# Decoder layer: differential self-attention, cross-attention, shared and routed expert feed-forward

A Trainium2 kernel in raw Bass, and a series of changes to it. Each change is traced through the code, then its result is given.

The kernel runs five hand-written engine programs over 16 batches of 128 tokens, ordered by named semaphores. Self-attention splits queries and keys into three bf16 parts, stores them in `qk_parts`, and SP fetches them back into three rotating buffers `Qp[u]` and `Kp[u]`; `Kp` keeps rows of ones that multiply the negated maxima which `put_max` places in `Qp`. Each of the 32 steps takes its maximum, then exponentiates, multiplies by `Vp` (values plus columns of ones for the denominator) and combines the results. Cross-attention and a shared expert follow. For the routed experts GpSimd scatters token rows into `x_slots`, the 128-row tiles are processed, and GpSimd gathers the results from `y_slots` into `back_to`, where VectorE adds them to `X`.

## The inputs

The reference program's inputs, by name, type and shape:

~~~text
x: float32 [16, 128, 256]
ctx_1024: float32 [16, 128, 256]
L0_attn_W_qkv: float32 [256, 768]
L0_attn_W_proj: float32 [256, 256]
L0_attn_b_proj: float32 [256]
L0_attn_lambda_q1: float32 [8]
L0_attn_lambda_k1: float32 [8]
L0_attn_lambda_q2: float32 [8]
L0_attn_lambda_k2: float32 [8]
L0_attn_subln_w: float32 [16]
L0_xattn_Wq: float32 [256, 256]
L0_xattn_bq: float32 [256]
L0_xattn_Wk: float32 [256, 256]
L0_xattn_bk: float32 [256]
L0_xattn_Wv: float32 [256, 256]
L0_xattn_bv: float32 [256]
L0_xattn_Wf: float32 [256, 256]
L0_xattn_bf: float32 [256]
L0_ffn_router_w: float32 [256, 16]
L0_ffn_expert_bias: float32 [16]
L0_ffn_shared_w1: float32 [1, 256, 1024]
L0_ffn_shared_w2: float32 [1, 256, 1024]
L0_ffn_shared_w3: float32 [1, 1024, 256]
L0_ffn_routed_w1: float32 [16, 256, 256]
L0_ffn_routed_w2: float32 [16, 256, 256]
L0_ffn_routed_w3: float32 [16, 256, 256]
~~~

## The kernel

This version passes the check below. Parts that the changes do not touch are left out, as marked.

~~~python
from contextlib import ExitStack
import numpy as np
import concourse.bass as bass
from concourse import mybir
ALU = mybir.AluOpType
ACT = mybir.ActivationFunctionType
F32 = mybir.dt.float32
BF16 = mybir.dt.bfloat16
I32 = mybir.dt.int32
U32 = mybir.dt.uint32
AX_X = mybir.AxisListType.X
ds = bass.ds
P = 128
NB, D = 16, 256
T = NB * P
KT = D // P
H, HD = 16, 8
VD = 2 * HD
VP = 32
LAMBDA_INIT = 0.8 - 0.6 * float(np.exp(-0.3 * 12))
EPS = 1e-5
FLT_MAX = float(np.finfo(np.float32).max)
SQ_MAX = (FLT_MAX / VD) ** 0.5 * (1 - 2.0 ** -20)
SUM_MAX = FLT_MAX / VD ** 2
TEMPERATURE = 8.0
NE, RH, SH = 16, 256, 1024
NT = (2 * T + NE * (P - 1)) // P
ZT, EL = 4, 4
CB = 4
NC = NB // CB
CT = CB * P
PAIRS = [(0, 0), (1, 1), (0, 2), (1, 0), (2, 0), (0, 1)]
Q_RUNS = [(0, 0, 2), (2, 0, 3), (5, 0, 1)]
K_RUNS = [(0, 0, 3), (3, 0, 1), (4, 0, 2)]
HU = H // 2
MU = 2 * HU
MG = P // 2
PIECES = len(Q_RUNS) + len(K_RUNS)
FETCHES = 2 * PIECES
STORES = 3
UNITS, LEAD = 3, 3
STEPS = 2 * NB
CS = 2 * CB
KQ = len(PAIRS) * HD
KM = KQ + 3
FS = SH // P
TURN_AT = {2: 1, 3: 9}
VALUES_AT = {2: 8, 3: 16}
CTX_AT = {0: 17, 1: 22, 2: 27}
OUT_AT = {0: 20, 1: 25, 2: 30}
WEIGHTS_AT = 14
LIFT_AT = 7
class Own:
    def __init__(self, eng, sem):
        self.eng, self.sem, self.n = eng, sem, 0
    def mark(self, ins):
        ins.then_inc(self.sem, 1)
        self.n += 1
    def settle(self):
        self.eng.wait_ge(self.sem, self.n)
def decoder_layer(nc, x, ctx_1024, W_qkv, W_proj, b_proj, lq1, lk1, lq2, lk2, subln_w,
                  Wq, bq, Wk, bk, Wv, bv, Wf, bf, router_w, expert_bias,
                  sw1, sw2, sw3, rw1, rw2, rw3, out, qk_parts, x_slots, y_slots):
    es = ExitStack()
    with es:
        def sem(name):
            return es.enter_context(nc.semaphore(name))
        ps = es.enter_context(nc.psum_tensor("ps", [P, 8, 512], F32))
        arena = es.enter_context(nc.sbuf_tensor("arena", [P, 53200], F32))
        BASE = 16512
        def at(offset, name, shape, dt=F32):
            return nc.alloc_sbuf_tensor_at(name, shape, dt, offset=BASE + offset)
        class Shelf:
            def __init__(self, offset, end):
                self.offset, self.end = offset, end
            def put(self, name, shape, dt=F32):
                size = int(np.prod(shape[1:])) * (2 if dt is BF16 else 4)
                tile = at(self.offset, name, shape, dt)
                self.offset += -(-size // 32) * 32
                assert self.offset <= self.end, (name, self.offset, self.end)
                return tile
        X = at(0, "X", [P, NB, D])
# ... lines 83 to 120 left out
        OT = steps_.put("OT", [P, 2, 512])
# ... lines 122 to 131 left out
        A_T = at(139264, "A_T", [P, KT, D])
        M_T = at(141312, "M_T", [P, KT, D])
# ... lines 134 to 142 left out
        U = at(160768, "U", [P, NB, D])
# ... lines 144 to 150 left out
        XN = at(110592, "XN", [P, NB, D])
# ... lines 152 to 183 left out
        V = Own(nc.vector, sem("vector_order"))
        G = Own(nc.gpsimd, sem("gpsimd_order"))
# ... lines 186 to 189 left out
        filled, ident_made, identb_made = sem("filled"), sem("ident_made"), sem("identb_made")
        mpart_cleared, k_ones, v_ones = sem("mpart_cleared"), sem("k_ones"), sem("v_ones")
        wqk_put = sem("wqk_put")
        qk_made, firsts, rests, seconds, thirds = (sem(n) for n in ("qk_made", "firsts", "rests", "seconds", "thirds"))
        v_made, vt_put, parts_stored = sem("v_made"), sem("vt_put"), sem("parts_stored")
        packed = [sem(f"packed{u}") for u in range(UNITS)]
        scored, maxed, chained, parted, m_turned, m_copied = (
            sem(n) for n in ("scored", "maxed", "chained", "parted", "max_turned", "max_copied"))
# ... lines 198 to 201 left out
            sem(n) for n in ("lifted", "wf_turned", "wf_put", "a_made", "a_put", "b_made", "b_put", "m_made", "m_put"))
        lam_summed, lam_exped, lam_made, wp_made = (sem(n) for n in ("lam_summed", "lam_exped", "lam_made", "wp_made"))
        o_clipped, o_squared, o_summed, bp_added, o_normed, o_made = (
            sem(n) for n in ("o_clipped", "o_squared", "o_summed", "bp_added", "o_normed", "o_made"))
        ctx_turned, cT_put, keys_made, kT_put, vals_made, u_put = (
            sem(n) for n in ("ctx_turned", "cT_put", "keys_made", "kT_put", "vals_made", "u_put"))
        x_added, ctx_added, s_made, nm_made, p_exped, p_turned, pT_put = (
            sem(n) for n in ("x_added", "ctx_added", "s_made", "nm_made", "p_exped", "p_turned", "pT_put"))
        f_made, fo_put, gelued, x_done = (sem(n) for n in ("f_made", "fo_put", "gelued", "x_done"))
        zeroed = sem("x_slots_zeroed")
        logits_made, logits_put, sigmoided = sem("logits_made"), sem("logits_put"), sem("sigmoided")
        gates_in, ups_made, silued, gated, down_made, shared_added = (
            sem(n) for n in ("gates_in", "ups_made", "silued", "gated", "down_made", "shared_added"))
        router_consts, chosen_both, ranked, slotted, experts_known = (
            sem(n) for n in ("router_consts", "chosen_both", "ranked", "slotted", "experts_known"))
        scattered = sem("scattered")
        fetched = [sem(f"fetched{p}") for p in range(2)]
        stored = [sem(f"stored{p}") for p in range(2)]
        r_turned, xt_put, r_raised, r_acted, r_gated, r_flipped, ht_put, r_lowered, y_put = (
            sem(n) for n in ("r_turned", "xt_put", "r_raised", "r_acted", "r_gated", "r_flipped", "ht_put", "r_lowered",
                             "y_put"))
        gathered = [sem(f"gathered{c}") for c in range(NC)]
        routed_added, out_stored = sem("routed_added"), sem("out_stored")
        LATER = 16 * (3 + 2 + 4 + 16 + 4)
        def rows(t, c):
            return t[:, c * CB:(c + 1) * CB, :]
        def batch(s):
            return s // CS * CB + s % CB
        def parts_of(q, part_):
            return mpart[:, q, 0:6 * HU].rearrange("p (m i a h) -> p i a m h", m=2, i=3, a=2)[:, part_, :, :, :]
        def attn_of(c):
            return Ob[:, c * CB:(c + 1) * CB, :, :, :, :].rearrange("p b a k i d -> p (b a k i) d")
        def wide(v):
            return v[:, :].unsqueeze(1).to_broadcast([P, NB, NE])
        def per_token(v):
            return v.unsqueeze(2).to_broadcast([P, NB, NE])
        def flat(v):
            return v[:, :, :].rearrange("p j e -> p (j e)")
        def qk_bank(c, f):
            return f if c < 2 else 6 + f % 2
        def tensor_program():
            t = nc.tensor
            def turn(N, n, bank, tile):
                for j in range(CB):
                    t.wait_ge(N.normed, CB * n + j + 1)
                    for k in range(KT):
                        lo = (j % 2 * KT + k) * P
                        r = t.transpose(ps[:, bank + j // 2, lo:lo + P], tile[:, j, k * P:(k + 1) * P], ident[:, :])
                    if j % 2:
                        r.then_inc(N.turned, 1)
# ... lines 252 to 274 left out
            def scores(s, a):
                u, lo, n = s // CB % UNITS, s % CB * P, 2 * s + a
                if a == 0:
                    t.wait_ge(packed[u], 16 * FETCHES * (s // CB // UNITS + 1))
                if n:
                    t.wait_ge(maxed, n)
# ... lines 281 to 286 left out
            def turn_max(s):
                t.wait_ge(parted, s + 1)
                if s:
                    t.wait_ge(m_copied, s)
                t.transpose(ps[:, 5, 0:P // 2].bitcast(BF16), mpart[:, s % 4, :], identb[:, :]).then_inc(m_turned, 1)
# ... lines 292 to 341 left out
            def multiply_m():
                t.wait_ge(a_put, 1)
                for k in range(KT):
                    for e in range(KT):
                        r = t.matmul(ps[:, 7, k * D:(k + 1) * D], Wraw[:, 2, e, k * P:(k + 1) * P], WfT[:, e, :],
                                     start=(e == 0), stop=(e == KT - 1))
                r.then_inc(m_made, 1)
            def turn_context(c, bank):
# ... lines 350 to 354 left out
                else:
                    t.wait_ge(maxed, 2 * STEPS)
                for j in range(CB):
                    for k in range(KT):
# ... lines 359 to 362 left out
            def project_keys(c, e, bank):
                t.wait_ge(cT_put, 2 * (c + 1))
                if c == NC - 1:
                    t.wait_ge(exped, 2 * STEPS)
                for k in range(KT):
                    r = t.matmul(ps[:, bank, :], A_T[:, k, e * P:(e + 1) * P], cT[:, k, :],
                                 start=(k == 0), stop=(k == KT - 1))
                r.then_inc(keys_made, 1)
# ... lines 371 to 425 left out
            def route_logits(c):
                t.wait_ge(norm3.put, 2 * (c + 1))
                for j in range(CB):
                    for k in range(KT):
                        r = t.matmul(ps[:, 4, j * NE:(j + 1) * NE], xT3[c][:, k, j * P:(j + 1) * P], Wr[:, k, :],
                                     start=(k == 0), stop=(k == KT - 1))
                r.then_inc(logits_made, 1)
# ... lines 433 to 459 left out
            def turn_p(c):
                t.wait_ge(p_exped, c + 1)
                for j in range(CB):
                    r = t.transpose(ps[:, 7, j * P:(j + 1) * P], pr_[:, j, :], ident[:, :])
                r.then_inc(p_turned, 1)
# ... lines 465 to 498 left out
            def lower(n):
# ... lines 500 to 507 left out
                r.then_inc(r_lowered, 1)
            t.wait_ge(ident_made, 1)
            for c in range(2):
                turn(norm, c, 4, xn)
# ... lines 512 to 539 left out
            pv(STEPS - 1, 1)
            t.wait_ge(o_turned, STEPS)
            turn(norm, NC, 4, xn)
            turn_context(NC - 1, 0)
# ... lines 544 to 606 left out
            t.matmul(ps[:, 6, 0:NB * NE], ones[:, :], before[:, 0:NB, :].rearrange("p b e -> p (b e)"),
                     start=False, stop=True)
            t.matmul(ps[:, 7, 0:NE], ones[:, :], before[:, NB, :], start=True, stop=True).then_inc(ranked, 1)
            for f in (6, 7):
                up(1, f)
# ... lines 612 to 640 left out
        def vector_program():
            v = nc.vector
            def stats(N, n, c):
# ... lines 644 to 649 left out
                r.then_inc(N.stated, 1)
            def normalize(N, n, c, tile):
                v.wait_ge(N.scaled, n + 1)
                if n:
                    v.wait_ge(N.turned, 2 * n)
                for j in range(CB):
                    v.tensor_scalar(tile[:, j, :], X[:, c * CB + j, :], N.mv[:, j, 0:1], N.y[:, j:j + 1],
                                    ALU.subtract, ALU.mult).then_inc(N.normed, 1)
            def step(ins):
                V.mark(ins)
                V.settle()
# ... lines 661 to 670 left out
            def subtract_first(c, f):
                n = 4 * c + f
                v.wait_ge(firsts, n + 1)
                if n >= 2:
                    v.wait_ge(thirds, n - 1)
                v.tensor_tensor(rest[:, f % 2, :], ps[:, qk_bank(c, f), :], part[:, 0, f, :], ALU.subtract).then_inc(rests, 1)
# ... lines 677 to 686 left out
            def max_of(s, a):
                if a == 0 and s >= 4:
                    v.wait_ge(parted, s - 3)
                v.wait_ge(scored, 2 * s + a + 1)
                v.tensor_reduce(nmax[:, s % 4, a, :, :], ps[:, 0:2, :].rearrange("p m (h t) -> p m h t", h=4),
                                AX_X, ALU.max, negate=True).then_inc(maxed, 1)
            def turn_o(s):
                v.wait_ge(pv_done, 2 * s + 2)
                if s >= 2:
                    v.wait_ge(combined, s - 1)
                v.transpose(OT[:, s % 2, :], ps[:, 4, :]).then_inc(o_turned, 1)
            def invert(s):
                v.wait_ge(o_turned, s + 1)
                v.reciprocal(rden[:, s % 2, :, :],
                             OT[:, s % 2, :].rearrange("p (a k d) -> p a k d", a=4, k=4)[:, :, :, VD]).then_inc(inverted, 1)
            def prepare_weights():
                v.wait_ge(later_in, LATER)
# ... lines 704 to 714 left out
                V.settle()
                v.tensor_scalar(neg_lam[:, :], lw[:, 4:5], -LAMBDA_INIT, None, ALU.add).then_inc(lam_made, 1)
            def lift_queries():
                V.mark(v.tensor_reduce(lift[:, :], Wraw[:, 0, :, :], AX_X, ALU.add))
# ... lines 719 to 727 left out
            def put_biases():
                v.wait_ge(b_made, 1)
                v.tensor_copy(kb_c[:, :], ps[:, 6, 0:KT]).then_inc(b_put, 1)
                v.tensor_tensor(bf_b[:, :], ps[:, 6, D:2 * D], bf_b[:, :], ALU.add).then_inc(b_put, 1)
# ... lines 732 to 738 left out
            def root_o():
                inv_sqrt(yo_[:, :], va[:, :])
                step(v.tensor_tensor(yo_[:, :], yo_[:, :], fits[:, :], ALU.mult))
            def norm_o(c):
                step(v.tensor_tensor(attn_of(c), attn_of(c), yo_[:, :].unsqueeze(2).to_broadcast([P, 64, VD]), ALU.mult))
                if c >= 2:
                    v.wait_ge(o_made, 2 * (c - 1))
                v.transpose(oT[:, c % 2, :, :, :].rearrange("p b a t -> p (b a t)"),
                            attn_of(c).rearrange("p b d -> p (b d)")).then_inc(o_normed, 1)
            def add_o(c, bank):
                v.wait_ge(bp_added, c + 1)
                for i in range(2):
                    v.wait_ge(o_made, 2 * c + i + 1)
                    xi = X[:, c * CB + 2 * i:c * CB + 2 * i + 2, :]
                    v.tensor_tensor(xi, ps[:, bank + i, :].rearrange("p (j d) -> p j d", j=2), xi, ALU.add).then_inc(x_added, 1)
# ... lines 754 to 779 left out
            def max_cross(c):
                v.wait_ge(s_made, c + 1)
                V.mark(v.tensor_reduce(nm[:, :], ps[:, 6, :].rearrange("p (j t) -> p j t", j=CB), AX_X, ALU.max, negate=True))
                V.settle()
                v.tensor_scalar(nm[:, :], nm[:, :], 1.0 / TEMPERATURE, None, ALU.mult).then_inc(nm_made, 1)
            def put_logits(c):
                v.wait_ge(logits_made, c + 1)
                v.tensor_copy(score[:, c * CB:(c + 1) * CB, :].rearrange("p j e -> p (j e)"),
                              ps[:, 4, 0:CB * NE]).then_inc(logits_put, 1)
# ... lines 789 to 796 left out
            def add_cross(c):
                v.wait_ge(ctx_added, c + 1)
                for i in range(2):
                    v.wait_ge(gelued, 2 * c + i + 1)
                    xi = X[:, c * CB + 2 * i:c * CB + 2 * i + 2, :]
                    v.tensor_tensor(xi, xi, fo[:, 2 * i:2 * i + 2, :], ALU.add).then_inc(x_done, 1)
# ... lines 803 to 809 left out
            def add_shared(c, j):
                v.wait_ge(down_made, CB * c + j + 1)
                xj = X[:, c * CB + j, :]
                v.tensor_tensor(xj, ps[:, 2 + j % 2, 0:D], xj, ALU.add).then_inc(shared_added, 1)
            def choose(chosen):
                step(v.tensor_reduce(top[:, :], sel[:, :, :], AX_X, ALU.max))
                step(v.tensor_tensor(eq[:, :, :], sel[:, :, :], per_token(top[:, :]), ALU.is_equal))
                step(v.tensor_tensor(eq[:, :, :], eq[:, :, :], wide(back), ALU.mult))
                step(v.tensor_reduce(top[:, :], eq[:, :, :], AX_X, ALU.max))
                step(v.tensor_tensor(chosen[:, :, :], eq[:, :, :], per_token(top[:, :]), ALU.is_equal))
            def route():
# ... lines 821 to 866 left out
                step(v.tensor_reduce(tile_no[0:1, :], ended[0:1, :, :], AX_X, ALU.add))
                v.tensor_scalar(expert_of[0:1, :], tile_no[0:1, :], float(NE - 1), None, ALU.min).then_inc(experts_known, 1)
            def gate_routed(n):
                p = n % 2
                v.wait_ge(r_acted, n + 1)
                v.tensor_tensor(sa[:, p, :], sa[:, p, :], ps[:, 2 + p, RH:2 * RH], ALU.mult).then_inc(r_gated, 1)
            def put_y(n):
                p = n % 2
                v.wait_ge(r_lowered, n + 1)
                if n >= 2:
                    v.wait_ge(stored[p], 16 * (n // 2))
                v.tensor_copy(yo[:, p, :], ps[:, 6 + p, 0:D]).then_inc(y_put, 1)
            def add_routed(b):
                v.scalar_tensor_tensor(X[:, b, :], back_to[0][:, b, :], gate[:, 0, b:b + 1], X[:, b, :],
                                       ALU.mult, ALU.add).then_inc(routed_added, 1)
                v.wait_ge(routed_added, 2 * b + 1)
                v.scalar_tensor_tensor(X[:, b, :], back_to[1][:, b, :], gate[:, 1, b:b + 1], X[:, b, :],
                                       ALU.mult, ALU.add).then_inc(routed_added, 1)
            v.memset(zero[:, :], 0.0)
            v.memset(minus_half[:, :], -0.5).then_inc(filled, 1)
            v.wait_ge(ident_made, 1)
            v.tensor_copy(identb[:, :], ident[:, :]).then_inc(identb_made, 1)
            v.memset(mpart[:, :, :], 0.0).then_inc(mpart_cleared, 1)
            v.wait_ge(x_in[0], 16)
# ... lines 891 to 923 left out
            for c in range(NC):
# ... lines 925 to 960 left out
                if c == 3:
                    add_shared(0, 1)
                normalize(norm3, c, c, rows(XN, c))
            add_shared(0, 2)
            add_shared(0, 3)
# ... lines 966 to 972 left out
                gate_up(2, f)
            for j in range(CB):
                add_shared(2, j)
            v.wait_ge(experts_known, 1)
            gate_routed(0)
            gate_routed(1)
            for n in range(NT):
                if n + 2 < NT:
                    gate_routed(n + 2)
                put_y(n)
            for f in range(FS):
                gate_up(NC - 1, f)
                if f >= 3:
                    c = (f - 3) // 2
                    if f % 2:
                        v.wait_ge(gathered[c], 16 * 2 * CB)
                        v.wait_ge(shared_added, CB * (c + 1))
                    for j in range(2 * ((f - 3) % 2), 2 * ((f - 3) % 2) + 2):
                        add_routed(c * CB + j)
            for j in range(CB):
                add_shared(NC - 1, j)
                if j < 2:
                    if j == 0:
                        v.wait_ge(gathered[2], 16 * 2 * CB)
                        v.wait_ge(shared_added, CB * 3)
                        add_routed(2 * CB + 2)
                    else:
                        add_routed(2 * CB + 3)
            v.wait_ge(gathered[3], 16 * 2 * CB)
            for j in range(CB):
                v.wait_ge(shared_added, 3 * CB + j + 1)
                add_routed(3 * CB + j)
        def scalar_program():
            a = nc.scalar
            def put_turned(N, n, bank, tile, plus=0.0):
                for i in range(2):
                    a.wait_ge(N.turned, 2 * n + i + 1)
                    a.activation(tile[:, :, 2 * i * P:2 * (i + 1) * P].rearrange("p k (j t) -> p k j t", j=2),
                                 ps[:, bank + i, :].rearrange("p (j k t) -> p k j t", j=2, k=KT),
                                 ACT.Copy, bias=plus).then_inc(N.put, 1)
            def put_first(c, f):
                a.wait_ge(qk_made, 4 * c + f + 1)
                if c and f == 0:
                    a.wait_ge(parts_stored, 16 * STORES * c)
                a.activation(part[:, 0, f, :], ps[:, qk_bank(c, f), :], ACT.Copy).then_inc(firsts, 1)
            def put_second(c, f):
                a.wait_ge(rests, 4 * c + f + 1)
                a.activation(part[:, 1, f, :], rest[:, f % 2, :], ACT.Copy).then_inc(seconds, 1)
            def put_values(c, i):
                if c == 0 and i == 0:
                    a.wait_ge(v_ones, 1)
                if c >= 2:
                    a.wait_ge(pv_done, 2 * CS * (c - 1))
                a.wait_ge(v_made, 2 * c + i + 1)
                a.activation(Vp[:, c % 2, 2 * i:2 * i + 2, :, 0:VD],
                             ps[:, 6 + i, :].rearrange("p (j h d) -> p j h d", j=2, h=H), ACT.Copy).then_inc(vt_put, 1)
            def copy_max(s):
                a.wait_ge(m_turned, s + 1)
                if s >= 4:
                    a.wait_ge(m_put[s % 4], 32 * (s // 4))
                a.activation(mT[:, s % 4, :], ps[:, 5, 0:P // 2].bitcast(BF16), ACT.Copy).then_inc(m_copied, 1)
            def exp(s, a_):
                n = 4 * (s % 2) + 2 * a_
                a.wait_ge(s_done, 2 * s + a_ + 1)
                if s >= 2:
                    a.wait_ge(pv_done, 2 * (s - 2) + a_ + 1)
                a.activation(prob[:, n:n + 2, :], ps[:, 2:4, :], ACT.Exp, scale=HD ** -0.5).then_inc(exped, 1)
            def square_o(c):
                a.wait_ge(o_clipped, c + 1)
                a.activation(sq[:, :, :], sq[:, :, :], ACT.Square, scale=1.0 / VD).then_inc(o_squared, 1)
            def put_weights(tile, bank, made, put):
                a.wait_ge(made, 1)
                a.activation(tile[:, :, :], ps[:, bank, :].rearrange("p (k e) -> p k e", k=KT), ACT.Copy).then_inc(put, 1)
            def put_context(c, bank):
                for i in range(2):
                    a.wait_ge(ctx_turned, 2 * c + i + 1)
                    a.activation(cT[:, :, 2 * i * P:2 * (i + 1) * P].rearrange("p k (j t) -> p k j t", j=2),
                                 ps[:, bank + i, :].rearrange("p (j k t) -> p k j t", j=2, k=KT), ACT.Copy).then_inc(cT_put, 1)
            def put_keys(c, e, bank):
                a.wait_ge(keys_made, KT * c + e + 1)
                if c == 0 and e == 0:
                    a.wait_ge(parts_stored, 16 * STORES * NC)
                    a.wait_ge(thirds, 4 * NC)
                a.activation(kT[:, c, e, :], ps[:, bank, :], ACT.Identity, bias=kb_c[:, e:e + 1]).then_inc(kT_put, 1)
            def put_u(c, i, bank):
                a.wait_ge(vals_made, 2 * c + i + 1)
                a.wait_ge(o_normed, c + 1)
                a.activation(U[:, c * CB + 2 * i:c * CB + 2 * i + 2, :], ps[:, bank, :].rearrange("p (j d) -> p j d", j=2),
                             ACT.Copy).then_inc(u_put, 1)
            def between(s, a_):
                for c, s0 in TURN_AT.items():
# ... lines 1064 to 1093 left out
            def exp_cross(c):
                a.wait_ge(nm_made, c + 1)
                for j in range(CB):
                    r = a.activation(pr_[:, j, :], ps[:, 6, j * P:(j + 1) * P], ACT.Exp, scale=1.0 / TEMPERATURE,
                                     bias=nm[:, j:j + 1], accum_out=den[:, j:j + 1])
                r.then_inc(p_exped, 1)
            def put_p(c):
                a.wait_ge(p_turned, c + 1)
                a.activation(pT[:, :, :].rearrange("p b t -> p (b t)"), ps[:, 7, :], ACT.Copy).then_inc(pT_put, 1)
            def gelu(c):
                a.wait_ge(fo_put, CB * (c + 1))
                for i in range(2):
                    a.activation(fo[:, 2 * i:2 * i + 2, :], fo[:, 2 * i:2 * i + 2, :], ACT.Gelu).then_inc(gelued, 1)
            def silu_up(c, f):
                n = FS * c + f
                a.wait_ge(gates_in, n + 1)
                if n >= 2:
                    a.wait_ge(gated, n - 1)
                a.activation(sil[:, f % 2, :], ps[:, 0, :], ACT.Silu).then_inc(silued, 1)
            def put_x(n):
                p = n % 2
                a.wait_ge(r_turned, n + 1)
                if n >= 2:
                    a.wait_ge(r_raised, n - 1)
                a.activation(xt[:, p, :, :].rearrange("p k t -> p (k t)"), ps[:, p, 0:D], ACT.Copy).then_inc(xt_put, 1)
            def act_routed(n):
                p = n % 2
                a.wait_ge(r_raised, n + 1)
                if n >= 2:
                    a.wait_ge(r_flipped, n - 1)
                a.activation(sa[:, p, :], ps[:, 2 + p, 0:RH], ACT.Silu).then_inc(r_acted, 1)
            def put_h(n):
                p = n % 2
                a.wait_ge(r_flipped, n + 1)
                if n >= 2:
                    a.wait_ge(r_lowered, n - 1)
                a.activation(ht[:, p, :, :].rearrange("p k t -> p (k t)"), ps[:, 4 + p, 0:D], ACT.Copy).then_inc(ht_put, 1)
            def store_y(n):
                p = n % 2
                a.wait_ge(y_put, n + 1)
                a.dma_start(y_slots[n * P:(n + 1) * P, :], yo[:, p, :]).then_inc(stored[p], 16)
            for c in range(2):
                put_turned(norm, c, 4, xT)
                for f in range(4):
                    put_first(c, f)
                for i in range(2):
                    put_values(c, i)
            a.wait_ge(lam_summed, 1)
            a.activation(lw[:, 2:4], lw[:, 0:2], ACT.Exp).then_inc(lam_exped, 1)
            for s in range(LEAD - 1):
                copy_max(s)
            for s in range(STEPS):
                exp(s, 0)
                between(s, 0)
                exp(s, 1)
                if s + LEAD - 1 < STEPS:
                    copy_max(s + LEAD - 1)
                between(s, 1)
# ... lines 1152 to 1211 left out
        def gpsimd_program():
            g = nc.gpsimd
            def scale(N, n):
                g.wait_ge(N.stated, n + 1)
                g.tensor_scalar(N.y[:, :], N.mv[:, :, 1], EPS, None, ALU.add).then_inc(N.eps_added, 1)
                g.wait_ge(N.eps_added, n + 1)
                g.tensor_tensor(N.y[:, :], N.y[:, :], minus_half[:, :], ALU.pow).then_inc(N.scaled, 1)
            def add_bias(c):
                g.tensor_tensor(rows(X, c), rows(X, c), bp_b[:, :].unsqueeze(1).to_broadcast([P, CB, D]),
                                ALU.add).then_inc(bp_added, 1)
            def put_third(c, f):
                g.wait_ge(seconds, 4 * c + f + 1)
                if c and f == 0:
                    g.wait_ge(parts_stored, 16 * STORES * c)
                g.tensor_tensor(part[:, 2, f, :], rest[:, f % 2, :], part[:, 1, f, :], ALU.subtract).then_inc(thirds, 1)
# ... lines 1227 to 1238 left out
            def combine(s):
# ... lines 1240 to 1242 left out
                g.wait_ge(inverted, s + 1)
                g.tensor_scalar(rd[:, :, 1, :], rd[:, :, 1, :], neg_lam[:, 0:1], None, ALU.mult).then_inc(weighed, 1)
                g.wait_ge(weighed, 2 * s + 1)
                for m in range(2):
# ... lines 1247 to 1250 left out
                g.tensor_tensor(Ob[:, batch(s), half, :, :, :].rearrange("p k i d -> p i k d"),
                                o12[:, 0, :, :].rearrange("p i (k d) -> p i k d", d=VD),
                                o12[:, 1, :, :].rearrange("p i (k d) -> p i k d", d=VD), ALU.add).then_inc(combined, 1)
            def clip_o(c):
                g.wait_ge(combined, CS * (c + 1))
                if c:
                    g.wait_ge(o_summed, c)
                g.tensor_scalar(sq[:, :, :], attn_of(c), SQ_MAX * VD, -SQ_MAX * VD, ALU.min, ALU.max).then_inc(o_clipped, 1)
            def add_context(c):
                g.wait_ge(norm.normed, CB * (NC + c + 1))
                g.tensor_tensor(rows(X, c), rows(X, c), rows(Cx, c), ALU.add).then_inc(ctx_added, 1)
            def between(s):
                for c, s0 in TURN_AT.items():
                    if s == s0 - 2:
                        scale(norm, c)
                    if s0 < s - 1 <= s0 + 4:
                        put_third(c, s - s0 - 2)
                for c in range(NC - 1):
                    if s == CS * c + 9:
                        clip_o(c)
                if s == OUT_AT[0] + 2:
                    scale(norm, NC)
                if s in (11, 13, 16, 18):
                    add_bias((11, 13, 16, 18).index(s))
            G.mark(g.memset(ident[:, :], 0.0))
            G.settle()
            g.affine_select(out=ident[:, :], in_=ident[:, :], compare_op=ALU.not_equal, fill=1.0, base=0,
                            pattern=[[-1, P]], channel_multiplier=1).then_inc(ident_made, 1)
            g.memset(Kp[0][:, :, :], 1.0).then_inc(k_ones, 1)
            g.wait_ge(filled, 1)
            scale(norm, 0)
            g.memset(Vp[:, :, :, :, :], 1.0).then_inc(v_ones, 1)
            scale(norm, 1)
            for u in range(1, UNITS):
                g.memset(Kp[u][:, :, :], 1.0).then_inc(k_ones, 1)
            for f in range(4):
                put_third(0, f)
            scale(norm, 2)
            for f in range(4):
                put_third(1, f)
            g.wait_ge(mpart_cleared, 1)
            split_max(0)
            split_max(1)
            g.wait_ge(lam_made, 1)
            g.wait_ge(later_in, LATER)
            for s in range(STEPS):
                if s + LEAD - 1 < STEPS:
                    split_max(s + LEAD - 1)
                if s:
                    combine(s - 1)
                between(s)
            combine(STEPS - 1)
            clip_o(NC - 1)
            for c in range(NC):
                add_context(c)
                if c < NC - 1:
                    scale(norm, NC + c + 1)
                scale(norm3, c)
            g.iota(back[:, :], pattern=[[-1, NE]], base=NE, channel_multiplier=0, allow_small_or_imprecise_dtypes=True)
            g.iota(e_less[:, :, :], pattern=[[1, NE], [-1, NE]], base=0, channel_multiplier=0,
                   allow_small_or_imprecise_dtypes=True)
            g.iota(tile_no[:, :], pattern=[[1, NT]], base=0, channel_multiplier=0, allow_small_or_imprecise_dtypes=True)
            g.memset(ones[:, :], 1.0)
            G.mark(g.memset(earlier[:, :], 1.0))
            G.settle()
            g.affine_select(out=earlier[:, :], in_=earlier[:, :], compare_op=ALU.is_gt, fill=0.0, base=0,
                            pattern=[[1, P]], channel_multiplier=-1).then_inc(router_consts, 1)
            g.wait_ge(zeroed, 16 * -(-NT // ZT))
            g.wait_ge(slotted, 1)
            for i in range(2):
                for b in range(NB):
                    g.indirect_dma_start(
                        out=x_slots, out_offset=bass.IndirectOffsetOnAxis(ap=slot_i[:, i, b:b + 1].bitcast(U32), axis=0),
                        in_=XN[:, b, :], in_offset=None).then_inc(scattered, 16)
            g.wait_ge(stored[0], 16 * ((NT + 1) // 2))
            g.wait_ge(stored[1], 16 * (NT // 2))
            g.wait_ge(scattered, 16 * 2 * NB)
            for b in range(NB):
                for i in range(2):
                    g.indirect_dma_start(
                        out=back_to[i][:, b, :], out_offset=None, in_=y_slots,
                        in_offset=bass.IndirectOffsetOnAxis(ap=slot_i[:, i, b:b + 1].bitcast(U32), axis=0),
                    ).then_inc(gathered[b // CB], 16)
        def sync_program():
            q = nc.sync
            xv = x.rearrange("b p d -> p b d")
            ov = out.rearrange("b p d -> p b d")
            cv = ctx_1024.rearrange("b p d -> p b d")
            def later(dst, src):
                q.dma_start(dst, src).then_inc(later_in, 16)
            def row(w, n):
                return w.rearrange("(o n) -> o n", o=1).to_broadcast([P, n])
            def store_part(c, i):
                q.wait_ge((firsts, seconds, thirds)[i], 4 * (c + 1))
                q.dma_start(qk_parts[c, :, i, :, :, :].rearrange("f d m t -> (d m) f t"),
                            part[:, i, :, :]).then_inc(parts_stored, 16)
            def fetch(unit, pieces):
                c, half, u = unit // 2, unit % 2, unit % UNITS
                if unit < UNITS:
                    q.wait_ge(k_ones, unit + 1)
                else:
                    q.wait_ge(s_done, CS * (unit - UNITS + 1))
                q.wait_ge(parts_stored, 16 * STORES * (c + 1))
                for n, (tile, f, (r0, p0, np_)) in enumerate(
                        [(Qp[u], half, run) for run in Q_RUNS] + [(Kp[u], 2 + half, run) for run in K_RUNS]):
                    if n in pieces:
                        for m in range(2):
                            to = MG * m + r0 * HD
                            q.dma_start(tile[to:to + np_ * HD, :, :].rearrange("p h t -> p (h t)"),
                                        qk_parts[c, f, p0:p0 + np_, :, m * HU:(m + 1) * HU, :].rearrange(
                                            "q d h t -> (q d) (h t)")).then_inc(packed[u], 16)
            def put_max(s):
                u, lo = s // CB % UNITS, s % CB * P
                q.wait_ge(m_copied, s + 1)
                for m in range(2):
                    q.dma_start(Qp[u][MG * m + KQ:MG * m + KM, :, lo:lo + P],
                                mT[3 * HU * m:3 * HU * (m + 1), s % 4, :]).then_inc(m_put[s % 4], 16)
            def fetch_context(c):
                q.dma_start(rows(Cx, c), rows(cv, c)).then_inc(ctx_in[c], 16)
            def zero_slots(n):
                z = min(ZT, NT - n)
                q.dma_start(x_slots[n * P:(n + z) * P, :].rearrange("(n p) d -> p n d", p=P),
                            zero[:, :].unsqueeze(1).to_broadcast([P, z, D])).then_inc(zeroed, 16)
            def fetch_x(n):
                p = n % 2
                if n >= 2:
                    q.wait_ge(r_turned, n - 1)
                q.dma_start(xg[:, p, :], x_slots[n * P:(n + 1) * P, :]).then_inc(fetched[p], 16)
            def put_out(c):
                q.wait_ge(routed_added, 2 * CB * (c + 1))
                q.dma_start(rows(ov, c), rows(X, c)).then_inc(out_stored, 16)
# ... lines 1382 to 1396 left out
            for j in range(4):
                for i in range(2):
                    r0 = 32 * j + VD * i
                    later(Wp[r0:r0 + VD, :, :], W_proj.rearrange("(a i j d) n -> i j d a n", i=2, j=4, d=VD)[i, j])
                    later(sub_c[r0:r0 + VD, :], subln_w.rearrange("(d o) -> d o", o=1))
            for i, w in enumerate((Wq, Wk, Wv, Wf)):
                later(Wraw[:, i, :, :], w.rearrange("(e p) d -> p e d", p=P))
            for i in range(STORES):
                store_part(0, i)
            fetch(0, range(PIECES))
            for i in range(STORES):
                store_part(1, i)
            fetch(1, range(PIECES))
            for s in range(LEAD - 1):
                put_max(s)
            for s in range(STEPS):
                if s + LEAD - 1 < STEPS:
                    put_max(s + LEAD - 1)
                for c, s0 in TURN_AT.items():
                    if s == s0 + 5:
                        store_part(c, 0)
                    if s == s0 + 6:
                        store_part(c, 1)
                        store_part(c, 2)
                if s // CB + UNITS - 1 < STEPS // CB and s % CB:
                    fetch(s // CB + UNITS - 1, range(2 * (s % CB) - 2, 2 * (s % CB)))
                if s in (3, 7, 11, 15):
                    fetch_context(s // CB)
                if s == 23:
                    q.dma_start(Wr[:, :, :], router_w.rearrange("(k p) e -> p k e", p=P)).then_inc(router_in, 16)
                    q.dma_start(eb[:, :], row(expert_bias, NE)).then_inc(router_in, 16)
                if s == 25:
                    q.wait_ge(s_done, CS * 6)
                    q.dma_start(W1s[:, :, :], sw1[0].rearrange("(k p) f -> p k f", p=P)).then_inc(shared_in, 16)
                if s == 26:
                    q.dma_start(W2s[:, :, :], sw2[0].rearrange("(k p) f -> p k f", p=P)).then_inc(shared_in, 16)
                if s == 29:
                    q.wait_ge(s_done, CS * 7)
                    q.dma_start(W3s[:, :, :], sw3[0].rearrange("(f p) d -> p f d", p=P)).then_inc(shared_in, 16)
            for n in range(0, NT, ZT):
                zero_slots(n)
            q.wait_ge(x_done, 2 * NC)
            q.wait_ge(ctx_added, NC)
            for e in range(0, NE, EL):
                q.dma_start(W3[:, e:e + EL, :, :].rearrange("p e k d -> p (e k) d"),
                            rw3[e:e + EL].rearrange("e (k p) d -> p (e k) d", p=P)).then_inc(routed_in, 16)
            for e in range(0, NE, EL):
                if e == NE - EL:
                    q.wait_ge(experts_known, 1)
                for i, w in enumerate((rw1, rw2)):
                    q.dma_start(W12[:, e:e + EL, :, i * RH:(i + 1) * RH].rearrange("p e k f -> p (e k) f"),
                                w[e:e + EL].rearrange("e (k p) f -> p (e k) f", p=P)).then_inc(routed_in, 16)
            q.wait_ge(scattered, 16 * 2 * NB)
            for n in range(NT):
                fetch_x(n)
            for c in range(NC):
                put_out(c)
            q.wait_ge(out_stored, 16 * NC)
        tensor_program()
        vector_program()
        scalar_program()
        gpsimd_program()
        sync_program()
_INS = ['x', 'ctx_1024', 'L0_attn_W_qkv', 'L0_attn_W_proj', 'L0_attn_b_proj', 'L0_attn_lambda_q1',
        'L0_attn_lambda_k1', 'L0_attn_lambda_q2', 'L0_attn_lambda_k2', 'L0_attn_subln_w', 'L0_xattn_Wq',
        'L0_xattn_bq', 'L0_xattn_Wk', 'L0_xattn_bk', 'L0_xattn_Wv', 'L0_xattn_bv', 'L0_xattn_Wf', 'L0_xattn_bf',
        'L0_ffn_router_w', 'L0_ffn_expert_bias', 'L0_ffn_shared_w1', 'L0_ffn_shared_w2', 'L0_ffn_shared_w3',
        'L0_ffn_routed_w1', 'L0_ffn_routed_w2', 'L0_ffn_routed_w3']
def scratch(nc):
    return [nc.dram_tensor("qk_parts", (NC, 4, 3, HD, MU, CT), BF16, kind="Internal").ap(),
            nc.dram_tensor("x_slots", (NT * P, D), F32, kind="Internal").ap(),
            nc.dram_tensor("y_slots", (NT * P, D), F32, kind="Internal").ap()]
def kernel(**inputs):
# ... lines 1470 to 1473 left out
    for name in _INS:
        a = np.ascontiguousarray(inputs[name])
        arrays[f"in_{name}_dram"] = a
        args.append(nc.dram_tensor(f"in_{name}_dram", a.shape, F32, kind="ExternalInput").ap())
    args.append(nc.dram_tensor("out_0_dram", (NB, P, D), F32, kind="ExternalOutput").ap())
# ... lines 1479 to 1483 left out
~~~

## The check

Each version is built for the chip and then run in the instruction-level simulator with its race detector on. The run must end, and the outputs must be finite and agree with the reference within bounds. A version can fail by a data race (a PSUM bank conflict among them), a semaphore race, a deadlock, NaN or inf, wrong values, a read of memory that it has not written, or a refusal by the build. The simulator fills memory that was never written with NaN and refuses most reads of bytes that still belong to an earlier tile.

## Change 1, to the kernel above

~~~diff
--- before.py
+++ after.py
@@ -44,6 +44,7 @@
 KQ = len(PAIRS) * HD
 KM = KQ + 3
 FS = SH // P
+TWO_ONES = float(np.array([0x3F803F80], np.uint32).view(np.float32)[0])
 TURN_AT = {2: 1, 3: 9}
 VALUES_AT = {2: 8, 3: 16}
 CTX_AT = {0: 17, 1: 22, 2: 27}
@@ -1004,6 +1005,12 @@
                 add_routed(3 * CB + j)
         def scalar_program():
             a = nc.scalar
+            def fill(tile, value, made):
+                nothing = ident[:, 0:1]
+                if len(tile.shape) == 3:
+                    nothing = nothing.unsqueeze(2)
+                a.activation(tile, nothing.to_broadcast(list(tile.shape)), ACT.Copy, scale=0.0,
+                             bias=value).then_inc(made, 1)
             def put_turned(N, n, bank, tile, plus=0.0):
                 for i in range(2):
                     a.wait_ge(N.turned, 2 * n + i + 1)
@@ -1132,6 +1139,11 @@
                 p = n % 2
                 a.wait_ge(y_put, n + 1)
                 a.dma_start(y_slots[n * P:(n + 1) * P, :], yo[:, p, :]).then_inc(stored[p], 16)
+            a.wait_ge(ident_made, 1)
+            fill(Kp[0][:, :, :].rearrange("p h t -> p (h t)").bitcast(F32), TWO_ONES, k_ones)
+            fill(Vp[:, :, :, :, VD:VP].rearrange("p c b h d -> p (c b h) d"), 1.0, v_ones)
+            for u in range(1, UNITS):
+                fill(Kp[u][:, :, :].rearrange("p h t -> p (h t)").bitcast(F32), TWO_ONES, k_ones)
             for c in range(2):
                 put_turned(norm, c, 4, xT)
                 for f in range(4):
@@ -1276,13 +1288,9 @@
             G.settle()
             g.affine_select(out=ident[:, :], in_=ident[:, :], compare_op=ALU.not_equal, fill=1.0, base=0,
                             pattern=[[-1, P]], channel_multiplier=1).then_inc(ident_made, 1)
-            g.memset(Kp[0][:, :, :], 1.0).then_inc(k_ones, 1)
             g.wait_ge(filled, 1)
             scale(norm, 0)
-            g.memset(Vp[:, :, :, :, :], 1.0).then_inc(v_ones, 1)
             scale(norm, 1)
-            for u in range(1, UNITS):
-                g.memset(Kp[u][:, :, :], 1.0).then_inc(k_ones, 1)
             for f in range(4):
                 put_third(0, f)
             scale(norm, 2)
@@ -1418,8 +1426,8 @@
                     if s == s0 + 6:
                         store_part(c, 1)
                         store_part(c, 2)
-                if s // CB + UNITS - 1 < STEPS // CB and s % CB:
-                    fetch(s // CB + UNITS - 1, range(2 * (s % CB) - 2, 2 * (s % CB)))
+                if s // CB + UNITS - 1 < STEPS // CB and s % CB < 3:
+                    fetch(s // CB + UNITS - 1, range(2 * (s % CB), 2 * (s % CB) + 2))
                 if s in (3, 7, 11, 15):
                     fetch_context(s // CB)
                 if s == 23:
~~~

The change moves the filling of `Kp` and of the `VD:VP` columns of `Vp` with ones from `memset` to ScalarE's `fill`, and issues each later `fetch` one step earlier. Two things are to be checked: whether every element of `Kp` and `Vp` that is read holds a written, correct value, and whether `s_done` and `parts_stored` order each earlier `fetch` after the accesses it depends on.

Each `Kp[u]` is eight heads of 512 bf16 per partition, 2048 F32 words. ScalarE waits for `ident_made` before the first `fill`, so its input is 0 or 1; `scale=0.0` with `bias=value` leaves the word 0x3F803F80, two bf16 ones. `fetch` later replaces rows 0 to 47 of each 64-row half. ScalarE's queue is strict FIFO (the Trainium skill, "PSUM — Partial Sum Buffer"), so `k_ones` at `unit + 1` means `Kp[unit]` is full. In `Vp` the fill writes columns 16 to 31 and `put_values` columns 0 to 15, so both tiles are written and correct.

`exp` waits for `2 * s + a_ + 1`: two `s_done` per step, eight per unit. `fetch(3, ...)`, now at `s` 4 to 6, waits for 8, which ends unit 0, the previous user of buffer 0. `fetch(4, ...)` at `s` 8 waits for `parts_stored` at 144, and `store_part(2, ...)` is issued at `s` 6 and 7. At `s` 16 unit 6 needs the stores of `s` 14 and 15. `put_max` has been issued through step `s + 2`, so these waits can be met.

Verdict: it passes the check.

Result: the version passed the check.

## Change 2, to the kernel above

~~~diff
--- before.py
+++ after.py
@@ -44,6 +44,7 @@
 KQ = len(PAIRS) * HD
 KM = KQ + 3
 FS = SH // P
+IN_FLIGHT = 2
 TURN_AT = {2: 1, 3: 9}
 VALUES_AT = {2: 8, 3: 16}
 CTX_AT = {0: 17, 1: 22, 2: 27}
@@ -1004,6 +1005,12 @@
                 add_routed(3 * CB + j)
         def scalar_program():
             a = nc.scalar
+            def fill(tile, value, made):
+                nothing = ident[:, 0:1]
+                if len(tile.shape) == 3:
+                    nothing = nothing.unsqueeze(2)
+                a.activation(tile, nothing.to_broadcast(list(tile.shape)), ACT.Copy, scale=0.0,
+                             bias=value).then_inc(made, 1)
             def put_turned(N, n, bank, tile, plus=0.0):
                 for i in range(2):
                     a.wait_ge(N.turned, 2 * n + i + 1)
@@ -1319,6 +1326,8 @@
             g.wait_ge(slotted, 1)
             for i in range(2):
                 for b in range(NB):
+                    if i * NB + b >= IN_FLIGHT:
+                        g.wait_ge(scattered, 16 * (i * NB + b - IN_FLIGHT + 1))
                     g.indirect_dma_start(
                         out=x_slots, out_offset=bass.IndirectOffsetOnAxis(ap=slot_i[:, i, b:b + 1].bitcast(U32), axis=0),
                         in_=XN[:, b, :], in_offset=None).then_inc(scattered, 16)
@@ -1327,6 +1336,9 @@
             g.wait_ge(scattered, 16 * 2 * NB)
             for b in range(NB):
                 for i in range(2):
+                    if 2 * b + i >= IN_FLIGHT:
+                        n = 2 * b + i - IN_FLIGHT
+                        g.wait_ge(gathered[n // 2 // CB], 16 * (n % (2 * CB) + 1))
                     g.indirect_dma_start(
                         out=back_to[i][:, b, :], out_offset=None, in_=y_slots,
                         in_offset=bass.IndirectOffsetOnAxis(ap=slot_i[:, i, b:b + 1].bitcast(U32), axis=0),
~~~

The change adds an uncalled `fill` helper and makes the GpSimd queue wait, before each scatter and gather from the third on, for the transfer `IN_FLIGHT` places earlier. Two things are to be checked: whether a `scattered` count reached with two scatters outstanding identifies the scatter that has landed, and whether each `gathered` index and count identifies the completed gather while another may be incrementing the same semaphore.

The scatter loop numbers its transfers `i * NB + b`. Number 2 waits for `scattered` at 16 * (2 - 2 + 1) = 16, meant to show that number 0 has landed. Numbers 0 and 1 were issued with no wait between them, and each adds 16 to the one `scattered`. The Trainium skill, "DMA: Bandwidth & Descriptors", states that a transfer's 16 increments come from engines that finish independently, and that transfers in flight need a semaphore each. A count of 16 can come from number 0, from number 1, or from eight engines of each. The wait identifies no scatter: a semaphore race.

The gather loop holds the same fault. At `b` 1, `i` 0 it waits for `gathered[0]` at 16 while both gathers of `b` 0 add to it. It stands behind `g.wait_ge(scattered, 16 * 2 * NB)` on the same queue, so the scatter's wait is met first. A chip's data would not be harmed, because readers wait for full totals: 512 on `scattered` and 128 on each `gathered[c]`.

Verdict: it fails with a semaphore race.

Result: the version failed with a semaphore race.

~~~text
SemaphoreRace: Pool (I-8635) waits for semaphore $214 scattered >= 16, which can be met by Pool (I-8629) (incremented it to 16) and also by Pool (I-8632) (incremented it to 32): on hardware the wait may pass after either.
~~~

## Change 3, on top of change 1

~~~diff
--- before.py
+++ after.py
@@ -44,7 +44,6 @@
 KQ = len(PAIRS) * HD
 KM = KQ + 3
 FS = SH // P
-TWO_ONES = float(np.array([0x3F803F80], np.uint32).view(np.float32)[0])
 TURN_AT = {2: 1, 3: 9}
 VALUES_AT = {2: 8, 3: 16}
 CTX_AT = {0: 17, 1: 22, 2: 27}
@@ -1139,11 +1138,6 @@
                 p = n % 2
                 a.wait_ge(y_put, n + 1)
                 a.dma_start(y_slots[n * P:(n + 1) * P, :], yo[:, p, :]).then_inc(stored[p], 16)
-            a.wait_ge(ident_made, 1)
-            fill(Kp[0][:, :, :].rearrange("p h t -> p (h t)").bitcast(F32), TWO_ONES, k_ones)
-            fill(Vp[:, :, :, :, VD:VP].rearrange("p c b h d -> p (c b h) d"), 1.0, v_ones)
-            for u in range(1, UNITS):
-                fill(Kp[u][:, :, :].rearrange("p h t -> p (h t)").bitcast(F32), TWO_ONES, k_ones)
             for c in range(2):
                 put_turned(norm, c, 4, xT)
                 for f in range(4):
@@ -1288,9 +1282,13 @@
             G.settle()
             g.affine_select(out=ident[:, :], in_=ident[:, :], compare_op=ALU.not_equal, fill=1.0, base=0,
                             pattern=[[-1, P]], channel_multiplier=1).then_inc(ident_made, 1)
+            g.memset(Kp[0][:, :, :], 1.0).then_inc(k_ones, 1)
             g.wait_ge(filled, 1)
             scale(norm, 0)
+            g.memset(Vp[:, :, :, :, :], 1.0).then_inc(v_ones, 1)
             scale(norm, 1)
+            for u in range(1, UNITS):
+                g.memset(Kp[u][:, :, :], 1.0).then_inc(k_ones, 1)
             for f in range(4):
                 put_third(0, f)
             scale(norm, 2)
~~~

The change returns the filling of `Kp` and `Vp` with ones to `memset` on GpSimd and keeps the earlier `fetch` schedule. Two things are to be checked: whether `k_ones` and `v_ones` order each `memset` before the `fetch` or `put_values` that overwrites its tile, and whether each `fetch`, at its earlier place, waits for the last reads of the `Qp` and `Kp` it replaces.

`fill` is no longer called, so only GpSimd increments `k_ones` and `v_ones`. Its queue fills `Kp[0]`, then all of `Vp`, then `Kp[1]` and `Kp[2]`. Each of its eight cores works in order and an instruction completes when all have finished (the Trainium skill, "GPSIMD Engine Reference"), so `k_ones` at `unit + 1` means `Kp[unit]` is full. Units 0, 1 and 2 wait for 1, 2 and 3, unit 2 at `s` 0. `put_values(0, 0)` waits for `v_ones` at 1, and later `put_values` calls follow it on ScalarE's FIFO queue. The memsets stand ahead of `put_third`, so they need no stored part.

From unit 3 on, buffer `unit % UNITS` was last used by `unit - 3`. `exp` shows two `s_done` per step, eight per unit. `fetch(3, ...)` at `s` 4 waits for 8, the end of unit 0; `fetch(7, ...)` at `s` 20 waits for 40, the end of unit 4. Matmuls complete in program order, so the old reads are over. Those counts need only steps before `s`, and `put_max` has been issued through `s + 2`.

Verdict: it passes the check.

Result: the version passed the check.

## Change 4, to the kernel above

~~~diff
--- before.py
+++ after.py
@@ -214,13 +214,13 @@
             sem(n) for n in ("gates_in", "ups_made", "silued", "gated", "down_made", "shared_added"))
         router_consts, chosen_both, ranked, slotted, experts_known = (
             sem(n) for n in ("router_consts", "chosen_both", "ranked", "slotted", "experts_known"))
-        scattered = sem("scattered")
+        scattered = [sem(f"scattered{p}") for p in range(2)]
         fetched = [sem(f"fetched{p}") for p in range(2)]
         stored = [sem(f"stored{p}") for p in range(2)]
         r_turned, xt_put, r_raised, r_acted, r_gated, r_flipped, ht_put, r_lowered, y_put = (
             sem(n) for n in ("r_turned", "xt_put", "r_raised", "r_acted", "r_gated", "r_flipped", "ht_put", "r_lowered",
                              "y_put"))
-        gathered = [sem(f"gathered{c}") for c in range(NC)]
+        gathered = [[sem(f"gathered{i}_{c}") for c in range(NC)] for i in range(2)]
         routed_added, out_stored = sem("routed_added"), sem("out_stored")
         LATER = 16 * (3 + 2 + 4 + 16 + 4)
         def rows(t, c):
@@ -985,7 +985,8 @@
                 if f >= 3:
                     c = (f - 3) // 2
                     if f % 2:
-                        v.wait_ge(gathered[c], 16 * 2 * CB)
+                        for i in range(2):
+                            v.wait_ge(gathered[i][c], 16 * CB)
                         v.wait_ge(shared_added, CB * (c + 1))
                     for j in range(2 * ((f - 3) % 2), 2 * ((f - 3) % 2) + 2):
                         add_routed(c * CB + j)
@@ -993,12 +994,14 @@
                 add_shared(NC - 1, j)
                 if j < 2:
                     if j == 0:
-                        v.wait_ge(gathered[2], 16 * 2 * CB)
+                        for i in range(2):
+                            v.wait_ge(gathered[i][2], 16 * CB)
                         v.wait_ge(shared_added, CB * 3)
                         add_routed(2 * CB + 2)
                     else:
                         add_routed(2 * CB + 3)
-            v.wait_ge(gathered[3], 16 * 2 * CB)
+            for i in range(2):
+                v.wait_ge(gathered[i][3], 16 * CB)
             for j in range(CB):
                 v.wait_ge(shared_added, 3 * CB + j + 1)
                 add_routed(3 * CB + j)
@@ -1319,18 +1322,24 @@
             g.wait_ge(slotted, 1)
             for i in range(2):
                 for b in range(NB):
+                    n = i * NB + b
+                    if n >= 2:
+                        g.wait_ge(scattered[n % 2], 16 * (n // 2))
                     g.indirect_dma_start(
                         out=x_slots, out_offset=bass.IndirectOffsetOnAxis(ap=slot_i[:, i, b:b + 1].bitcast(U32), axis=0),
-                        in_=XN[:, b, :], in_offset=None).then_inc(scattered, 16)
+                        in_=XN[:, b, :], in_offset=None).then_inc(scattered[b % 2], 16)
             g.wait_ge(stored[0], 16 * ((NT + 1) // 2))
             g.wait_ge(stored[1], 16 * (NT // 2))
-            g.wait_ge(scattered, 16 * 2 * NB)
+            for p in range(2):
+                g.wait_ge(scattered[p], 16 * NB)
             for b in range(NB):
                 for i in range(2):
+                    if b:
+                        g.wait_ge(gathered[i][(b - 1) // CB], 16 * ((b - 1) % CB + 1))
                     g.indirect_dma_start(
                         out=back_to[i][:, b, :], out_offset=None, in_=y_slots,
                         in_offset=bass.IndirectOffsetOnAxis(ap=slot_i[:, i, b:b + 1].bitcast(U32), axis=0),
-                    ).then_inc(gathered[b // CB], 16)
+                    ).then_inc(gathered[i][b // CB], 16)
         def sync_program():
             q = nc.sync
             xv = x.rearrange("b p d -> p b d")
@@ -1446,7 +1455,8 @@
                 for i, w in enumerate((rw1, rw2)):
                     q.dma_start(W12[:, e:e + EL, :, i * RH:(i + 1) * RH].rearrange("p e k f -> p (e k) f"),
                                 w[e:e + EL].rearrange("e (k p) f -> p (e k) f", p=P)).then_inc(routed_in, 16)
-            q.wait_ge(scattered, 16 * 2 * NB)
+            for p in range(2):
+                q.wait_ge(scattered[p], 16 * NB)
             for n in range(NT):
                 fetch_x(n)
             for c in range(NC):
~~~

The change splits `scattered` by parity and `gathered` by `i`, and makes each scatter and gather wait for the previous one on its own sequence. Two things are to be checked: whether each wait on `scattered[n % 2]` matches the increments made on `scattered[b % 2]`, and whether the `gathered[i][c]` waits on both engines leave at most one outstanding gather per semaphore and cover every `back_to` read.

A scatter's number is `n = i * NB + b`. `NB` is 16, so `n % 2` equals `b % 2`, and wait and increment use the same semaphore. Before number `n`, exactly `n // 2` scatters of its parity have been issued, and the wait asks for `16 * (n // 2)`, all of them. Number 2 waits for 16 when only number 0 has used `scattered[0]`; number 17 waits for 128 after eight on `scattered[1]`. At most one scatter per semaphore is in flight. Each parity totals 16 scatters, 256, the `16 * NB` that GpSimd and SP both await.

Each `gathered[i][c]` takes four gathers. Before each batch `b` from 1 on the queue waits for `gathered[i][(b - 1) // CB]` at `16 * ((b - 1) % CB + 1)`, the previous gather of the same `i`; at `b` 4 that is 64 on `gathered[i][0]`, its total. Every count therefore has a single source. VectorE waits for both `i` at `16 * CB` = 64 before a chunk's first `add_routed`: at `f` 3, 5 and 7 for chunks 0 to 2, and after the loops for chunk 3.

Verdict: it passes the check.

Result: the version passed the check.
